# A change to a kernel

A Trainium2 kernel in raw Bass. Each change is traced through the code before it is run; then its result is given, and at the end why.

## The inputs

From the reference program:

~~~python
kernel_name = 'mk_cond_seq_d2_seqx_r4_1e7ce3'
~~~

The reference program's inputs, by name, type and shape:

~~~text
x: float32 [8, 256, 256]
cond_1024: float32 [8, 256]
mask_BxSxSx11_ik0: int32 [8, 256, 256, 11]
L0_cond_W_self: float32 [256, 512]
L0_cond_b_self: float32 [256]
L0_cond_w_bias: float32 [11]
L0_cond_b_bias: float32 []
L0_cond_Wq: float32 [2, 256, 256]
L0_cond_bq: float32 [2, 256]
L0_cond_Wk: float32 [2, 256, 256]
L0_cond_bk: float32 [2, 256]
L0_cond_Wout: float32 [2, 16, 16, 256]
L0_cond_bout: float32 [2, 256]
L1_cond_Wm: float32 [256, 1536]
L1_cond_bm: float32 [1536]
L1_cond_Lam_re: float32 [64]
L1_cond_Lam_im: float32 [64]
L1_cond_B_re: float32 [64, 256]
L1_cond_B_im: float32 [64, 256]
L1_cond_C_re: float32 [256, 64]
L1_cond_C_im: float32 [256, 64]
L1_cond_D_diag: float32 [256]
L1_cond_log_step: float32 [64]
L1_cond_Wc: float32 [256, 512]
L1_cond_bc: float32 [512]
L1_cond_W1: float32 [256, 1024]
L1_cond_b1: float32 [1024]
L1_cond_W2: float32 [1024, 256]
L1_cond_b2: float32 [256]
~~~

## The kernel

This version passes the check below. Parts that the changes do not touch are left out, as marked.

~~~python
from contextlib import ExitStack
import numpy as np
import concourse.bass as bass
from concourse import mybir
F32 = mybir.dt.float32
F32R = mybir.dt.float32r
I32 = mybir.dt.int32
ALU = mybir.AluOpType
ACT = mybir.ActivationFunctionType
AX_X = mybir.AxisListType.X
P = 128
B = 8
N = 256
F = 256
KT = F // P
NT = N // P
D = 2
H = 16
G = F // H
M = 20
L = 11
HM = H * M
HB = P // G
# ... lines 24 to 26 left out
COPIES = 8
EDGE = F // 4
KV = B * M
GB = 4
GR = GB * M
S = 64
FF = 4 * F
FT = FF // P
# ... lines 35 to 44 left out
SIN_SCALE = 6.2831845
C_ID = 0
C_BSEL = C_ID + P
C_KVSEL = C_BSEL + B
# ... lines 49 to 55 stand in the diff
C_END = C_VMASK + CHUNK_AT[NC]
def value_runs():
    runs = []
    for c in range(NC):
        m, d = c * P % M, c * P // HM
        if CHUNK_COLS[c] is None:
# ... lines 62 to 67 left out
def constants():
    c = np.zeros((P, C_END), np.float32)
    c[:, C_ID:C_ID + P] = np.eye(P)
    rep = c[:, C_REP:C_REP + D * HM].reshape(P, D, H, M)
    for d in range(D):
        for m in range(M):
            rep[64 * d + m, d, :, m] = 1
            rep[64 * d + M + m, d, :, m] = 1
    for n in range(NC):
        for r in range(P):
            d, h = divmod((n * P + r) // M, H)
            if CHUNK_COLS[n] is None:
                a = (h * G - (F - EDGE) + EDGE, h * G)[d]
            else:
                a = h * G - CHUNK_COLS[n][0]
            c[r, C_VMASK + CHUNK_AT[n] + a:C_VMASK + CHUNK_AT[n] + a + G] = 1
    for b in range(B):
        for r in (b, 32 + b):
            c[r, C_BSEL + b] = 1
            c[r, C_KVSEL + b * M:C_KVSEL + (b + 1) * M] = 1
    c[:, C_TIME:C_TIME + N] = np.arange(N)
    c[:S, C_SIGN] = -1
# ... lines 90 to 95 stand in the diff
    with ctx:
        def sb(name, shape, dt=F32):
            return ctx.enter_context(nc.sbuf_tensor(name, shape, dt))
        def sem(name):
            return ctx.enter_context(nc.semaphore(name))
        def f32(ap):
# ... lines 102 to 108 stand in the diff
        wk, wq, wout = (stage[:, k].rearrange("p (k n) -> p k n", k=KT) for k in range(3))
        wself, wselfq = (stage[:, 3, k * KT * F:(k + 1) * KT * F].rearrange("p (k n) -> p k n", k=KT)
                         for k in range(2))
        w1 = stage[:, 0:2].rearrange("p a (b n) -> p (a b) n", n=FF)
        w2 = stage[:, 2:4].rearrange("p a (b n) -> p (a b) n", n=F)
# ... lines 114 to 121 stand in the diff
        late = sb("late", [P, KT * NMOD * P])
        wmod = late[:, :].rearrange("p (h k n) -> p (h k) n", h=2, k=KT)
        gl = late[:, FT * N:2 * FT * N].rearrange("p (k n) -> p k n", n=N)
        aT, cz, ffT, y2 = (late[:, 2 * k * N:(2 * k + 2) * N].rearrange("p (k n) -> p k n", n=N)
# ... lines 126 to 130 left out
        small = sb("small", [P, 2 * D * KT + NMOD + FT + 2 * KT])
        bq, bk, bmod, b12 = (small[:, a:b] for a, b in (
            (0, D * KT), (D * KT, 2 * D * KT), (2 * D * KT, 2 * D * KT + NMOD),
            (2 * D * KT + NMOD, 2 * D * KT + NMOD + FT + 2 * KT)))
# ... lines 135 to 144 stand in the diff
        lam = sb("lam", [P, 3])
        sc = sb("sc", [P, 40])
        sci = sb("sci", [P, 1], I32)
# ... lines 148 to 155 left out
        mod = sb("mod", [P, NMOD, B])
        par_a = sb("par_a", [P, B, 8])
        par_f = sb("par_f", [P, B, 8])
        pt = sb("pt", [P, 4, KT, B])
        xT = sb("xT", [P, KT, N])
        x = sb("x", [P, NT, F])
        adj = sb("adj", [P, NT * D * M, L], I32)
# ... lines 163 to 168 stand in the diff
        vbias = sb("vbias", [P, NT * D * M])
        masked = sb("masked", [P, NT * D * M])
        addv = sb("addv", [P, NT, D, M])
        addn = sb("addn", [P, NT, D, 64])
        addT = sb("addT", [P, NT, P], F32R)
        kbd = sb("kbd", [P, 2, D, KT, HB, M])
        vbd = sb("vbd", [P, CHUNK_AT[NC]])
        smax = sb("smax", [P, NT, D * H])
        soft = sb("soft", [P, NT, D * H, M])
# ... lines 178 to 203 left out
        sign = const[:, C_SIGN:C_SIGN + 1]
# ... lines 205 to 207 left out
        ps = ctx.enter_context(nc.psum_tensor("ps", [P, 8, 512], F32))
        ROWS, FEAT, SCORE, PROB, B6, B7 = 0, 1, 2, 4, 6, 7
        VO = PROB, B7
        sums_bank = lambda u: B7 if u == 1 else ROWS
        feat_bank = lambda u: B7 if u == 1 else FEAT
        query_bank = lambda u, d: (B7, SCORE + 1)[d] if u == 1 else ROWS + d
        def bank(n, *dims):
            size = int(np.prod(dims))
            return ps[:, n, 0:size] if len(dims) == 1 else ps[:, n, 0:size].rearrange(
                "p (a b) -> p a b", a=dims[0])
        s_bout = sem("bout_loaded")
        s_const, s_wselfq, s_rows, s_small, s_lam, s_bri, s_cri, s_wmod = (sem(n) for n in (
# ... lines 220 to 236 stand in the diff
            "s5_step", "turns_ready", "rot_ready", "bw_ready", "cw_ready", "bwt_ready", "bwt_copied"))
        tables_step, weights_step = sem("tables_step"), sem("weights_step")
        gelu_table = sem("gelu_table_loaded")
# ... lines 240 to 247 stand in the diff
            "counted", "label_weighed", "label_sums", "label_add", "add_ready", "addt_ready", "addt_copied"))
        kbd_ready, vbd_ready = [sem(f"kbd_ready_{k}") for k in range(2)], sem("vbd_ready")
        scored, maxed, shifted_s, exped, summed, inverted, probs_ready = (sem(n) for n in (
            "scored", "maxed", "shifted_ready", "exped", "summed", "inverted", "probs_ready"))
        pt_ready, pt_copied, attended, y_ready = (sem(n) for n in (
            "pt_ready", "pt_copied", "attended", "y_ready"))
        cur_a_s, cur_f_s, cur_g_s = sem("cur_a_ready"), sem("cur_f_ready"), sem("cur_g_ready")
        stats_s, mv_s, veps_s, rstd_s, mrs_s, ln_s, lnt_ready = ([sem(f"{n}_{k}") for k in range(2)] for n in (
            "stats_ready", "mean_var_ready", "var_eps_ready", "rstd_ready", "mean_rstd_ready", "ln_ready",
            "lnt_ready"))
        u_ready, gdu_ready, bu_ready, bu_turned, zin_s, z_s, cz_s, c_ready, a_ready, at_ready = (sem(n) for n in (
            "u_ready", "gdu_ready", "bu_ready", "bu_turned", "scan_input", "scanned", "scan_output",
            "c_ready", "a_ready", "at_ready"))
        z_turned = sem("z_turned")
        y2_ready, y2_copied, m_ready, m_hs, m_ls, h_ready, gelu_s, gl_hs, gl_ls = (sem(n) for n in (
            "y2_ready", "y2_copied", "m_ready", "m_h_ready", "m_l_ready", "h_ready", "gelu_done", "gelu_h_ready",
            "gelu_l_ready"))
        ff_ready, ff_copied, fft_ready, res_ready = (sem(n) for n in (
# ... lines 266 to 268 left out
        def waited(eng, signal, value):
            if not (isinstance(value, int) and value <= 0):
                eng.wait_ge(signal, value)
# ... lines 272 to 285 left out
        def _(sp):
            def load_xT(u):
                waited(sp, x_low, u)
                sp.dma_start(xT[:], dram["xT"][bass.ds(u, 1)].rearrange("b p k n -> (b p) k n")).then_inc(s_xT, 16)
            def load_adj(u):
                waited(sp, counted, u)
                waited(sp, label_floats, u)
                sp.dma_start(adj[:], dram["adj"][bass.ds(u, 1)].rearrange("b p t l -> (b p) t l")).then_inc(s_adj, 16)
            def load_x(u):
                waited(sp, y_ready, u)
                sp.dma_start(x[:], dram["x"][bass.ds(u, 1)].rearrange("b (t p) f -> p (b t) f", p=P)).then_inc(s_x, 16)
            def key_blocks(u):
                if u >= 2:
                    sp.wait_ge(scored, NT * (u - 1))
                for h in range(HB):
                    rows_h = slice(h * G, (h + 1) * G)
                    sp.dma_start(kbd[rows_h, u % 2, :, :, h, :],
                                 kh[rows_h, :, u * M:(u + 1) * M].rearrange("p (d k) m -> p d k m", d=D))                        .then_inc(kbd_ready[u % 2], 16)
            def value_rows(first, last, signal):
                values = dram["vo"].rearrange("b c m f -> (c m) b f")
                for m, col, at, wide in value_runs():
                    sp.dma_start(vo_rows[:, first:last, at:at + wide],
                                 values[m:m + P, first:last, col:col + wide]).then_inc(signal, 16)
            def copies_of_values(b):
                g, k = divmod(b, GB)
                sp.dma_start(dram["vo"][b].rearrange("c m f -> m c f"),
                             vo[k * M:(k + 1) * M, g].unsqueeze(1).broadcast_to([M, COPIES, D * F])).then_inc(vo_stored, 16)
            def store(u):
                sp.wait_ge(res_ready, GIVEN + u + 1)
                sp.dma_start(dram["out"][bass.ds(u, 1)].rearrange("b (t p) f -> p (b t) f", p=P), res[:])\
                    .then_inc(s_out, 16)
# ... lines 317 to 323 stand in the diff
            load_xT(0)
            sp.dma_start(const[:, 0:C_LATE], dram["const"][:, 0:C_LATE]).then_inc(s_const, 16)
            load("wq")
            load("wk")
            load_adj(0)
            load("wout")
            sp.dma_start(const[:, C_LATE:C_END], dram["const"][:, C_LATE:C_END]).then_inc(s_const_late, 16)
            load_xT(1)
# ... lines 332 to 354 stand in the diff
            load_adj(2)
            load_x(1)
            key_blocks(2)
# ... lines 358 to 360 left out
            for i in range(B - 4):
                key_blocks(i + 3)
# ... lines 363 to 366 left out
            key_blocks(B - 1)
            load_x(B - 1)
            for u in range(B - 4, B):
                store(u)
            sp.wait_ge(s_out, 16 * (GIVEN + B))
        @block.gpsimd
        def _(pool):
            step = stepper(pool, s5_step)
            def exp_steps(out, v, t):
# ... lines 376 to 378 left out
                step(pool.tensor_scalar(n, n, ROUND, None, ALU.subtract))
                step(pool.tensor_scalar(w, n, LN2_H, None, ALU.mult))
                step(pool.tensor_tensor(r, q, w, ALU.subtract))
                step(pool.tensor_scalar(w, n, LN2_L, None, ALU.mult))
                step(pool.tensor_tensor(r, r, w, ALU.subtract))
# ... lines 384 to 388 left out
            def x_parts(u):
                pool.wait_ge(x_high, u + 1)
                pool.tensor_tensor(x_l[:], xT[:], f32(x_h[:]), ALU.subtract).then_inc(x_low, 1)
            def label_weights(u):
                if u == 0:
                    pool.wait_ge(s_small, 16 * 2)
# ... lines 395 to 400 stand in the diff
                    pool.wait_ge(s_const_late, 16)
                if u <= 1:
                    pool.wait_ge((vo_first, vo_rest)[u], 16 * len(value_runs()))
                pool.tensor_tensor(vbd[:], vo_rows[:, u], const[:, C_VMASK:C_END], ALU.mult).then_inc(vbd_ready, 1)
            def probabilities(u, t):
                pool.wait_ge(inverted, NT * u + t + 1)
                pool.tensor_tensor(soft[:, t], soft[:, t], srec[:, t].unsqueeze(2).broadcast_to([P, D * H, M]),
# ... lines 408 to 415 left out
            def take_s5_params(u):
                if u == 0:
                    pool.wait_ge(params_step, 4)
                waited(pool, a_ready, KT * u)
                pool.tensor_copy(cur_a[:], par_a[:, bass.ds(u, 1), :].rearrange("p b k -> p (b k)"))\
                    .then_inc(cur_a_s, 1)
            def take_mlp_params(u):
                if u == 0:
                    pool.wait_ge(params_step, 11)
                waited(pool, m_ready, KT * u)
# ... lines 426 to 474 left out
            def input_scales():
# ... lines 476 to 479 left out
                step(pool.tensor_scalar(nr, nr, 1.0, None, ALU.subtract))
# ... lines 481 to 489 left out
                step(pool.tensor_tensor(ki, ki, e, ALU.subtract))
# ... lines 491 to 495 left out
            def low_part(name):
                whole, part_h, part_l = split[name]
                pool.wait_ge(high[name], 1)
                pool.tensor_tensor(part_l[:], whole[:], f32(part_h[:]), ALU.subtract).then_inc(low[name], 1)
            step(pool.memset(f32(ones_r[:]), 1.0), cleared)
# ... lines 501 to 503 left out
            lr, li, ls = lam[:, 0:1], lam[:, 1:2], lam[:, 2:3]
            dt, a, th, n, r, w = v(0), v(1), v(2), v(3), v(4), v(5)
            first_steps()
# ... lines 507 to 512 stand in the diff
            probabilities(0, 1)
            input_scales()
            take_s5_params(0)
# ... lines 516 to 520 left out
            low_part("w2")
# ... lines 522 to 526 left out
        def _(act):
            def tokens_high(u):
                act.wait_ge(s_xT, 16 * u + 16)
                waited(act, feat_ready, u)
                act.activation(x_h[:], xT[:], ACT.Copy).then_inc(x_high, 1)
            def label_float(u):
                act.wait_ge(s_adj, 16 * u + 16)
                waited(act, label_sums, u)
                act.activation(weighed[:], adj[:], ACT.Copy).then_inc(label_floats, 1)
            def features_high(u):
# ... lines 537 to 542 stand in the diff
                    waited(act, scored, NT * u)
                for k in range(KT):
                    act.activation(qT[:, d, k], bank(query_bank(u, d), KT, N)[:, k], ACT.Identity,
                                   bias=bq[:, d * KT + k:d * KT + k + 1]).then_inc(q_copied, 1)
            def additive(u):
                act.wait_ge(addt_ready, u + 1)
                act.activation(addT[:], bank(PROB + 1, NT, P), ACT.Copy).then_inc(addt_copied, 1)
# ... lines 550 to 552 left out
            def transposed(u, t):
                act.wait_ge(pt_ready, NT * u + t + 1)
                act.activation(pT[:, t], ps[:, PROB:PROB + 2].rearrange("p b n -> p (b n)")[:, 0:NC * P], ACT.Copy)\
                    .then_inc(pt_copied, 1)
            def s5_input(u):
                act.wait_ge(lnt_ready[0], u + 1)
                act.wait_ge(cur_a_s, u + 1)
                for k in range(KT):
                    act.activation(uT[:, k], bank(B6, KT, N)[:, k], ACT.Identity, bias=cur_a[:, 2 + k:3 + k],
                                   scale=cur_a[:, k:k + 1]).then_inc(u_ready, 1)
            def mlp_input(u):
                act.wait_ge(lnt_ready[1], u + 1)
                act.wait_ge(cur_f_s, u + 1)
                waited(act, m_ls, KT * u)
                waited(act, h_ready, FT // 2 * u)
                for k in range(KT):
                    act.activation(m_h[:, k], bank(B6, KT, N)[:, k], ACT.Identity, bias=cur_f[:, 2 + k:3 + k],
                                   scale=cur_f[:, k:k + 1]).then_inc(m_hs, 1)
                    act.activation(mt[:, k], bank(B6, KT, N)[:, k], ACT.Identity, bias=cur_f[:, 2 + k:3 + k],
                                   scale=cur_f[:, k:k + 1]).then_inc(m_ready, 1)
            def load_gelu_table(u):
                waited(act, gelu_table, u)
                act.activation(table_use[:], const[:, 0:1], ACT.Gelu_apprx_tanh).then_inc(gelu_table, 1)
            def gelus(u, q):
                if q == 0:
                    act.wait_ge(ff_ready, KT * (GIVEN + u))
                act.wait_ge(h_ready, FT // 2 * u + q + 1)
                for k in (2 * q, 2 * q + 1):
                    act.activation(gl[:, k], bank((PROB, B7)[q % 2], 2, N)[:, k % 2], ACT.Gelu_apprx_tanh,
                                   bias=b12[:, k:k + 1]).then_inc(gelu_s, 1)
                act.wait_ge(gelu_s, FT * u + 2 * q + 2)
                act.activation(gl_h[:, 2 * q:2 * q + 2], gl[:, 2 * q:2 * q + 2], ACT.Copy).then_inc(gl_hs, 1)
            def mlp_output(u):
                act.wait_ge(cur_g_s, u + 1)
                for k in range(KT):
                    act.wait_ge(ff_ready, KT * (GIVEN + u) + k + 1)
                    act.activation(ffT[:, k], ps[:, SCORE + k, 0:N], ACT.Identity, bias=cur_g[:, 2 + k:3 + k],
                                   scale=cur_g[:, k:k + 1]).then_inc(ff_copied, 1)
            def keep_y2(u):
                act.wait_ge(y2_ready, u + 1)
                act.wait_ge(res_ready, GIVEN + u)
                act.activation(y2_kept[:], y2[:], ACT.Copy).then_inc(y2_copied, 1)
# ... lines 595 to 600 stand in the diff
                queries(ua, 1)
                gelus(uc, 2)
                additive(ua)
                keep_y2(uc)
                gelus(uc, 3)
                if un is not None:
# ... lines 607 to 613 left out
                if un is not None:
# ... lines 615 to 625 left out
            def turn_c(uc):
                for q in range(FT // 2):
                    gelus(uc, q)
                keep_y2(uc)
                mlp_output(uc)
            def high_part(name):
# ... lines 632 to 640 stand in the diff
                    act.activation(bk4[:], bk, ACT.Copy, scale=0.25).then_inc(bk4_ready, 1)
                    act.wait_ge(bk4_ready, 1)
                act.wait_ge(kh_ready, d + 1)
                for k in range(KT):
                    act.activation(kh[:, d * KT + k], bank(SCORE + 1 + d, KT, KV)[:, k], ACT.Identity,
                                   bias=bk4[:, d * KT + k:d * KT + k + 1], scale=0.25).then_inc(kh_copied, 1)
# ... lines 647 to 650 left out
            def s5_weights():
                act.wait_ge(bwt_ready, 1)
                act.activation(bwT[:].rearrange("p k q -> p (k q)"), ps[:, PROB, 0:KT * P], ACT.Copy)\
                    .then_inc(bwt_copied, 1)
            act.dma_start(small[:], dram["small"]).then_inc(s_small, 16)
            act.dma_start(rows[:], dram["rows"]).then_inc(s_rows, 16)
            act.dma_start(cri[:], dram["c_ri"]).then_inc(s_cri, 16)
            act.dma_start(condT[:], dram["condT"]).then_inc(s_cond, 16)
            act.dma_start(wselfq[:], dram["wselfq"]).then_inc(s_wselfq, 16)
            tokens_high(0)
# ... lines 661 to 677 stand in the diff
            additive(0)
# ... lines 679 to 684 stand in the diff
            transposed(0, 1)
            additive(1)
            queries(1, 0)
# ... lines 688 to 694 left out
            high_part("w2")
# ... lines 696 to 701 left out
        def _(pe):
            def three(out, wh, wl, xh, xl, first, last):
                pe.matmul(out, wh, xh, start=first, stop=False, skip_group_check=True)
# ... lines 705 to 710 stand in the diff
                    pe.wait_ge(vo_copied, B // GB)
                if u >= 2:
                    pe.wait_ge(shifted_s, NT * u)
                for k in range(KT):
                    for part in (x_h, x_l):
                        last = pe.matmul(bank(sums_bank(u), N), ones_r[:], part[:, k], start=k == 0 and part is x_h,
                                         stop=k == KT - 1 and part is x_l)
                last.then_inc(row_sums, 1)
            def features(u):
                if u == 1:
                    pe.wait_ge(nz_ready, u + 1)
                if u >= 2:
                    pe.wait_ge(y_ready, u)
                for f in range(KT):
                    for k in range(KT):
                        cols = slice(f * P, (f + 1) * P)
                        three(bank(feat_bank(u), KT, N)[:, f], wself_h[:, k, cols], wself_l[:, k, cols], x_h[:, k],
                              x_l[:, k], f == 0 and k == 0, False)
            def condition_part(u):
                pe.wait_ge(nz_ready, u + 1)
                for f in range(KT):
                    last = pe.matmul(bank(feat_bank(u), KT, N)[:, f], qw[:, f * P:(f + 1) * P], nz[:], start=False,
                                     stop=f == KT - 1, skip_group_check=True)
                last.then_inc(feat_ready, 1)
            def queries(u, d):
                if u == 0 and d == 0:
                    pe.wait_ge(high["wq"], 1)
                    pe.wait_ge(low["wq"], 1)
                if d == 0:
# ... lines 740 to 745 stand in the diff
                        last = three(bank(query_bank(u, d), KT, N)[:, f], wq_h[:, k, cols], wq_l[:, k, cols],
                                     sf_h[:, k], sf_l[:, k], k == 0, k == KT - 1)
                last.then_inc(q_ready, 1)
            def additive(u):
# ... lines 750 to 752 left out
                waited(pe, pt_copied, NT * u)
                for t in range(NT):
                    last = pe.transpose(bank(PROB + 1, NT, P)[:, t], addn[:, t].rearrange("p d m -> p (d m)"), ident)
# ... lines 756 to 764 stand in the diff
                for d in range(D):
                    out = ps[:, (SCORE, ROWS)[t] + d, 0:HM]
                    pe.matmul(out, addT[:, t], rep_r[:, d], start=True, stop=False, skip_group_check=True)
                    for k in range(KT):
                        last = pe.matmul(out[:, k * HB * M:(k + 1) * HB * M], qT[:, d, k, rows_t],
                                         kbd[:, u % 2, d, k].rearrange("p h m -> p (h m)"), start=False,
                                         stop=k == KT - 1, skip_group_check=True)
                last.then_inc(scored, 1)
            def prob_transposes(u, t):
                if u == 0 and t == 0:
                    pe.wait_ge(vo_copied, 1)
                pe.wait_ge(probs_ready, NT * u + t + 1)
                waited(pe, pt_copied, NT * u + t)
                if t == 0:
                    waited(pe, gelu_s, FT * (u - 1) - 2)
                for c in range(NC):
                    last = pe.transpose(ps[:, PROB + c // 4, c % 4 * P:(c % 4 + 1) * P],
                                        soft[:, t].rearrange("p h m -> p (h m)")[:, c * P:(c + 1) * P], ident)
# ... lines 783 to 795 stand in the diff
                if t == 0:
                    pe.wait_ge(vbd_ready, u + 1)
                pe.wait_ge(pt_copied, NT * u + t + 1)
                for c in range(NC):
                    out, values = ps[:, FEAT, t * F:(t + 1) * F], vbd[:, CHUNK_AT[c]:CHUNK_AT[c + 1]]
                    if CHUNK_COLS[c] is None:
# ... lines 802 to 805 left out
                    last = pe.matmul(out, pT[:, t, c * P:(c + 1) * P], values, start=False,
                                     stop=t == NT - 1 and c == NC - 1, skip_group_check=True)
                if t == NT - 1:
                    last.then_inc(attended, 1)
            def ln_transposes(u, n):
                if u == 0 and n == 0:
                    pe.wait_ge(mod_copied, 1)
                if n == 0:
                    waited(pe, m_ready, KT * u)
                for t in range(NT):
                    pe.wait_ge(ln_s[n], NT * u + t + 1)
                    for k in range(KT):
                        last = pe.transpose(bank(B6, KT, N)[:, k, t * P:(t + 1) * P],
                                            ln[:, n, t, k * P:(k + 1) * P], ident)
                last.then_inc(lnt_ready[n], 1)
            def s5_in(u):
# ... lines 822 to 824 left out
                for k in range(KT):
                    last = pe.matmul(bank(B6, N), bwT[:, k], uT[:, k], start=k == 0, stop=k == KT - 1)
# ... lines 827 to 841 left out
            def mlp_up(u, q):
                if u == 0 and q == 0:
                    pe.wait_ge(vo_copied, B // GB)
                    pe.wait_ge(high["w1"], 1)
                    pe.wait_ge(low["w1"], 1)
# ... lines 847 to 851 left out
                if q >= 2:
                    pe.wait_ge(gelu_s, FT * u + 2 * q - 2)
                for j in range(2):
                    cols = slice((2 * q + j) * P, (2 * q + j + 1) * P)
# ... lines 856 to 859 left out
            def mlp_down(u, q, ua):
                if u == 0 and q == 0:
                    pe.wait_ge(high["w2"], 1)
                    pe.wait_ge(low["w2"], 1)
                if q == 0 and ua is not None:
                    pe.wait_ge(shifted_s, NT * ua + 1)
                pe.wait_ge(gl_hs, FT // 2 * u + q + 1)
                pe.wait_ge(gl_ls, FT // 2 * u + q + 1)
                for f in range(KT):
                    cols = slice(f * P, (f + 1) * P)
# ... lines 870 to 924 left out
            def turn_c(uc):
                for q in range(FT // 2):
                    mlp_up(uc, q)
                for q in range(FT // 2):
                    mlp_down(uc, q, None)
                mlp_transposes(uc)
            def modulations(first, last):
# ... lines 932 to 934 left out
                for j in range(first, last):
                    h, col = divmod(j * P, NMOD // 2 * P)
                    for k in range(KT):
                        done = pe.matmul(bank(B6, NMOD, B)[:, j], wmod[:, h * KT + k, col:col + P],
                                         condT[:, k, 0:B], start=k == 0, stop=k == KT - 1, skip_group_check=True)
                if last == NMOD:
                    done.then_inc(mod_ready, 1)
            def condition_rows():
                pe.wait_ge(s_cond, 16)
                pe.wait_ge(s_wselfq, 16)
                for k in range(KT):
                    pe.matmul(bank(B6, F), condT[:, k], wselfq[:, k], start=k == 0, stop=False)
                pe.wait_ge(s_rows, 16)
                pe.wait_ge(s_const, 16)
                pe.matmul(bank(B6, F), const[0:1, C_ROW:C_ROW + P], rows[:], start=False, stop=True)\
# ... lines 950 to 994 stand in the diff
                pe.wait_ge(pt_copied, NT)
                for k in range(KT):
                    last = pe.transpose(ps[:, PROB, k * P:(k + 1) * P], bw[:, k * P:(k + 1) * P], ident)
# ... lines 998 to 1043 left out
        def _(dve):
            def nonzero(u):
                dve.wait_ge(row_sums, u + 1)
                dve.tensor_scalar(nz[0:64], ps[0:64, sums_bank(u), 0:N], 0.0, const[0:64, bass.ds(u + C_BSEL, 1)],
                                  ALU.not_equal, ALU.mult).then_inc(nz_ready, 1)
            def features_low(u):
                dve.wait_ge(feat_h, u + 1)
                dve.tensor_tensor(sf_l[:], bank(feat_bank(u), KT, N), f32(sf_h[:]), ALU.subtract).then_inc(feat_l, 1)
# ... lines 1052 to 1054 left out
            def label_biases(u):
# ... lines 1056 to 1067 left out
                waited(dve, addt_ready, u)
                dve.tensor_copy(addn[:, :, :, 0:M].bitcast(F32R), addv[:]).then_inc(add_ready, 1)
                dve.wait_ge(add_ready, 2 * u + 1)
                dve.tensor_tensor(addn[:, :, :, M:2 * M].bitcast(F32R), addv[:], addn[:, :, :, 0:M],
                                  ALU.subtract).then_inc(add_ready, 1)
            def shift(u, t):
# ... lines 1074 to 1078 left out
                dve.tensor_tensor(soft[:, t].rearrange("p (d h) m -> p d h m", d=D), s,
                                  smax[:, t].rearrange("p (d h) -> p d h", d=D).unsqueeze(3)
                                  .broadcast_to([P, D, H, M]), ALU.subtract).then_inc(shifted_s, 1)
# ... lines 1082 to 1100 left out
            def normalize(u, n):
                v = (y, y2)[n]
                if u == 0 and n == 0:
                    dve.wait_ge(vo_stored, 16 * B)
                dve.wait_ge(mrs_s[n], u + 1)
                for t in range(NT):
                    dve.tensor_scalar(ln[:, n, t], v[:, t], rstd[:, n, t:t + 1], mrs[:, n, t:t + 1],
                                      ALU.mult, ALU.subtract).then_inc(ln_s[n], 1)
            def scan(u):
                dve.wait_ge(bu_ready, u + 1)
                dve.tensor_tensor(bu[:, 0], bank(B6, N), rot[:, 0], ALU.mult).then_inc(bu_turned, 1)
# ... lines 1112 to 1125 left out
                dve.tensor_tensor(cz, bu[:, 0], bu[:, 1], ALU.subtract).then_inc(cz_s, 1)
# ... lines 1127 to 1132 left out
            def s5_residual(u):
                dve.wait_ge(at_ready, u + 1)
                waited(dve, y2_copied, u)
                dve.tensor_tensor(y2[:], bank(B6, NT, F), y[:], ALU.add).then_inc(y2_ready, 1)
            def mlp_low(u):
                waited(dve, h_ready, FT // 2 * u)
                for k in range(KT):
                    dve.wait_ge(m_ready, KT * u + k + 1)
                    dve.tensor_tensor(m_l[:, k], mt[:, k], f32(m_h[:, k]), ALU.subtract).then_inc(m_ls, 1)
            def gelu_low(u, q):
                dve.wait_ge(gl_hs, FT // 2 * u + q + 1)
                two = slice(2 * q, 2 * q + 2)
                dve.tensor_tensor(gl_l[:, two], gl[:, two], f32(gl_h[:, two]), ALU.subtract).then_inc(gl_ls, 1)
            def result(u):
                dve.wait_ge(fft_ready, u + 1)
                dve.wait_ge(s_out, 16 * (GIVEN + u))
                dve.tensor_tensor(res[:], bank(B7, NT, F), y2_kept[:], ALU.add).then_inc(res_ready, 1)
# ... lines 1150 to 1192 left out
            def turn_c(uc):
                for q in range(FT // 2):
                    gelu_low(uc, q)
                result(uc)
            def low_part(name):
                whole, part_h, part_l = split[name]
                dve.wait_ge(high[name], 1)
                dve.tensor_tensor(part_l[:], whole[:], f32(part_h[:]), ALU.subtract).then_inc(low[name], 1)
            def x_parts(u):
                dve.wait_ge(x_high, u + 1)
                dve.tensor_tensor(x_l[:], xT[:], f32(x_h[:]), ALU.subtract).then_inc(x_low, 1)
            def condition_rows():
                dve.wait_ge(cond_ready, 1)
                dve.tensor_copy(qw[:], bank(B6, F)).then_inc(qw_ready, 1)
                dve.wait_ge(qw_ready, 1)
                for r in (32, 96):
                    dve.tensor_tensor(qw[r:r + 32], ps[r:r + 32, B6, 0:F], f32(qw[r:r + 32]), ALU.subtract)\
                        .then_inc(qw_ready, 1)
            def bias_rows():
                ones = const[64:P, C_BIASROW:C_BIASROW + 1]
                dve.wait_ge(s_const, 16)
                dve.tensor_copy(nz[64:P], ones.broadcast_to([64, N])).then_inc(nzkv_ready, 1)
                dve.tensor_copy(nzkv[64:P], ones.broadcast_to([64, KV])).then_inc(nzkv_ready, 1)
                dve.memset(f32(nz[0:64]), 0.0).then_inc(nzkv_ready, 1)
                dve.wait_ge(nzkv_ready, 3)
            def nonzero_keys():
                dve.wait_ge(kv_sums, 1)
# ... lines 1220 to 1235 stand in the diff
                dve.tensor_tensor(vo[:, g], ps[0:GR, VO[g], :], bout_rows[:], ALU.add).then_inc(vo_copied, 1)
            def turn_tables():
                step = stepper(dve, tables_step)
                dve.wait_ge(turn_parts, 1)
                dve.wait_ge(s_const_late, 16)
                time = const[:, C_TIME:C_TIME + N]
                T = lambda k: tb[k]
                step(dve.tensor_scalar(T(0), time, fh, None, ALU.mult))
                step(dve.tensor_scalar(T(1), T(0), ROUND, ROUND, ALU.add, ALU.subtract))
                step(dve.tensor_tensor(T(0), T(0), T(1), ALU.subtract))
# ... lines 1246 to 1248 left out
                step(dve.tensor_scalar(T(1), T(0), ROUND, ROUND, ALU.add, ALU.subtract))
                step(dve.tensor_scalar(T(2), T(3), ROUND, ROUND, ALU.add, ALU.subtract))
                step(dve.tensor_tensor(T(4), T(3), T(2), ALU.subtract), turns)
                step(dve.tensor_tensor(T(5), T(0), T(1), ALU.subtract), turns)
            step = stepper(dve, params_step)
            weight_step = stepper(dve, weights_step)
            def all_mods():
                dve.wait_ge(mod_ready, 1)
                dve.tensor_tensor(mod[:], bank(B6, NMOD, B), bmod.unsqueeze(2).broadcast_to([P, NMOD, B]), ALU.add)\
# ... lines 1258 to 1263 left out
            per_feature = lambda j: b12[:, j:j + KT].unsqueeze(2).broadcast_to([P, KT, B])
            def s5_params():
# ... lines 1266 to 1269 left out
                step(dve.tensor_tensor(pa[3], gate_a, per_feature(FT + KT), ALU.mult))
            def mlp_params():
# ... lines 1272 to 1277 left out
                step(dve.tensor_tensor(pf[3], gate_f, per_feature(FT), ALU.mult))
# ... lines 1279 to 1284 left out
            def s5_out_weights():
                dve.wait_ge(s_cri, 16)
                weight_step(dve.tensor_scalar(cw[:], cri[:], sign, -2.0, ALU.mult, ALU.mult), cw_ready)
# ... lines 1288 to 1310 stand in the diff
            shift(0, 0)
            nonzero(1)
            shift(0, 1)
# ... lines 1314 to 1337 left out
            low_part("w1")
# ... lines 1339 to 1343 left out
def kernel(x, cond_1024, mask_BxSxSx11_ik0, L0_cond_W_self, L0_cond_b_self, L0_cond_w_bias, L0_cond_b_bias,
# ... lines 1345 to 1391 left out
    dram = {n[3:]: nc.dram_tensor(n, a.shape, mybir.dt.from_np(a.dtype), kind="ExternalInput").ap()
            for n, a in arrays.items()}
    dram["out"] = nc.dram_tensor("out", (B, N, F), F32, kind="ExternalOutput").ap()
    dram["vo"] = nc.dram_tensor("vo", (B, COPIES, M, D * F), F32, kind="Internal").ap()
    build(nc, dram)
    return run_bass_kernel_spmd(nc, [arrays], core_ids=[0]).results[0]["out"]
~~~

## The check

Each version is built for the chip and then run in the instruction-level simulator with its race detector on. The run must end, and the outputs must be finite and agree with the reference within bounds. A version can fail by a data race, a semaphore race, a deadlock, NaN or inf, wrong values, a read of memory that it has not written, or a refusal by the build. The simulator fills memory that was never written with NaN and refuses most reads of bytes that still belong to an earlier tile.

## Change 1, to the kernel above

~~~diff
--- before.py
+++ after.py
@@ -49,7 +49,8 @@
 C_SIGN = C_KVSEL + KV
 C_ROW = C_SIGN + 1
 C_BIASROW = C_ROW + P
-C_LATE = C_BIASROW + 1
+C_HEAD = C_BIASROW + 1
+C_LATE = C_HEAD + HB
 C_TIME = C_LATE
 C_REP = C_TIME + N
 C_VMASK = C_REP + D * HM
@@ -90,6 +91,8 @@
     c[S:, C_SIGN] = 1
     c[0, C_ROW + 64] = c[0, C_ROW + 96] = 1
     c[64, C_BIASROW] = c[96, C_BIASROW] = 1
+    for h in range(HB):
+        c[h * G:(h + 1) * G, C_HEAD + h] = 1
     return c
 def build(nc, dram):
     ctx = ExitStack()
@@ -102,7 +105,6 @@
             return ap.bitcast(F32)
         const = sb("const", [P, C_END])
         ident = const[:, C_ID:C_ID + P]
-        ident_r = sb("ident_r", [P, P], F32R)
         rep_r = sb("rep_r", [P, D, HM], F32R)
         ones_r = sb("ones_r", [P, P], F32R)
         stage = sb("stage", [P, 4, KT * D * F])
@@ -114,8 +116,6 @@
         wself_h, wself_l = sb("wself_h", [P, KT, F], F32R), sb("wself_l", [P, KT, F], F32R)
         wq_h, wq_l = sb("wq_h", [P, KT, D * F], F32R), sb("wq_l", [P, KT, D * F], F32R)
         gl_h, gl_l = sb("gl_h", [P, FT, N], F32R), sb("gl_l", [P, FT, N], F32R)
-        wk_h, wk_l, wout_h, wout_l = (g[:, k * FT // 2:(k + 1) * FT // 2].rearrange("p (k a) n -> p k (a n)", k=KT)
-                                      for g in (gl_h, gl_l) for k in range(2))
         w1_h, w1_l = sb("w1_h", [P, KT, FF], F32R), sb("w1_l", [P, KT, FF], F32R)
         w2_h, w2_l = sb("w2_h", [P, FT, F], F32R), sb("w2_l", [P, FT, F], F32R)
         NMOD = 8 * KT
@@ -135,10 +135,9 @@
         lbias = sb("lbias", [P, L + 1])
         wbias, bbias = lbias[:, 0:L], lbias[:, L:L + 1]
         xkv = sb("xkv", [P, KT, KV])
-        xkv_h, xkv_l = sb("xkv_h", [P, KT, KV], F32R), sb("xkv_l", [P, KT, KV], F32R)
         nzkv = sb("nzkv", [P, KV], F32R)
         qw = sb("qw", [P, F], F32R)
-        skv_h, skv_l = sb("skv_h", [P, KT, KV], F32R), sb("skv_l", [P, KT, KV], F32R)
+        skv = sb("skv", [P, KT, KV])
         bk4 = sb("bk4", [P, D * KT])
         kh = sb("kh", [P, D * KT, KV])
         vo_rows = sb("vo_rows", [P, B, CHUNK_AT[NC]])
@@ -163,6 +162,7 @@
         x_h, x_l = sb("x_h", [P, KT, N], F32R), sb("x_l", [P, KT, N], F32R)
         nz = sb("nz", [P, N], F32R)
         sf_h, sf_l = sb("sf_h", [P, KT, N], F32R), sb("sf_l", [P, KT, N], F32R)
+        sf = sb("sf", [P, KT, N])
         qT = sb("qT", [P, D, KT, N])
         count = sb("count", [P, NT * D * M])
         weighed = sb("weighed", [P, NT * D * M, L])
@@ -220,17 +220,18 @@
             "const_loaded", "wselfq_loaded", "rows_loaded", "small_loaded", "lam_loaded", "b_loaded",
             "c_loaded", "wmod_loaded"))
         s_cond, s_const_late = sem("cond_loaded"), sem("const_late_loaded")
-        split = {"wself": (wself, wself_h, wself_l), "xkv": (xkv, xkv_h, xkv_l), "wk": (wk, wk_h, wk_l),
-                 "wq": (wq, wq_h, wq_l), "wout": (wout, wout_h, wout_l), "w1": (w1, w1_h, w1_l),
+        split = {"wself": (wself, wself_h, wself_l), "wq": (wq, wq_h, wq_l), "w1": (w1, w1_h, w1_l),
                  "w2": (w2, w2_h, w2_l)}
-        loaded, high, low = ({n: sem(n + end) for n in split} for end in ("_loaded", "_high", "_low"))
+        whole = {"xkv": xkv, "wk": wk, "wout": wout, **{n: parts[0] for n, parts in split.items()}}
+        high, low = ({n: sem(n + end) for n in split} for end in ("_high", "_low"))
+        loaded = {n: sem(n + "_loaded") for n in whole}
         cleared, consts_r, cond_ready, qw_ready, kv_sums, nzkv_ready = (sem(n) for n in (
             "cleared", "consts_rounded", "cond_part_ready", "qw_ready", "kv_sums", "nzkv_ready"))
-        skv_ready, skv_hs, skv_ls, kh_ready, kh_copied = (sem(n) for n in (
-            "skv_ready", "skv_h_ready", "skv_l_ready", "kh_ready", "kh_copied"))
+        skv_ready, skv_copied, kh_ready, kh_copied = (sem(n) for n in (
+            "skv_ready", "skv_copied", "kh_ready", "kh_copied"))
         vo_ready, vo_copied, vo_stored, vo_first, vo_rest = (sem(n) for n in (
             "vo_ready", "vo_copied", "vo_stored", "vo_rows_first", "vo_rows_rest"))
-        own_added = sem("own_added")
+        own_added, own_blocks = sem("own_added"), sem("own_blocks_ready")
         kbd_cleared, bk4_ready = sem("kbd_cleared"), sem("bk4_ready")
         mod_ready, mod_copied, params_step = sem("mod_ready"), sem("mod_copied"), sem("params_ready")
         s5_step, turns, rot_ready, bw_ready, cw_ready, bwt_ready, bwt_copied = (sem(n) for n in (
@@ -240,8 +241,8 @@
         turn_parts, b_scales = sem("turn_parts_ready"), sem("b_scales_ready")
         s_xT, s_x, s_adj, s_out = (sem(n) for n in ("xT_loaded", "x_loaded", "adj_loaded", "out_stored"))
         x_high, x_low = sem("x_high"), sem("x_low")
-        row_sums, nz_ready, feat_ready, feat_h, feat_l = (sem(n) for n in (
-            "row_sums", "nz_ready", "feat_ready", "feat_h_ready", "feat_l_ready"))
+        row_sums, nz_ready, feat_ready, feat_h, feat_l, feat_full = (sem(n) for n in (
+            "row_sums", "nz_ready", "feat_ready", "feat_h_ready", "feat_l_ready", "feat_full_ready"))
         q_ready, q_copied = sem("q_ready"), sem("q_copied")
         label_floats = sem("label_floats")
         counted, label_weighed, label_sums, label_add, add_ready, addt_ready, addt_copied = (sem(n) for n in (
@@ -317,7 +318,7 @@
             for signal, count in ((ff_copied, KT), (ff_ready, KT), (res_ready, 1), (s_out, 16)):
                 sp.sem_inc(signal, GIVEN * count)
             def load(name):
-                sp.dma_start(split[name][0][:], dram[name]).then_inc(loaded[name], 16)
+                sp.dma_start(whole[name][:], dram[name]).then_inc(loaded[name], 16)
             sp.dma_start(lam[:], dram["lam"]).then_inc(s_lam, 16)
             load("wself")
             load("xkv")
@@ -332,23 +333,23 @@
             sp.dma_start(late[:], dram["wmod"]).then_inc(s_wmod, 16)
             load_x(0)
             load_adj(1)
+            sp.wait_ge(vo_copied, 1)
+            copies_of_values(0)
             sp.wait_ge(kbd_cleared, 1)
             sp.wait_ge(kh_copied, D * KT)
-            key_blocks(0)
-            sp.wait_ge(vo_copied, 1)
-            copies_of_values(0)
+            key_blocks(1)
             sp.wait_ge(vo_stored, 16)
             value_rows(0, 1, vo_first)
-            sp.wait_ge(low["wk"], 1)
+            sp.wait_ge(kh_ready, D)
             sp.wait_ge(low["wq"], 1)
             load("w1")
-            sp.wait_ge(low["wout"], 1)
-            sp.wait_ge(cond_ready, 1)
+            sp.wait_ge(low["wself"], 1)
+            sp.wait_ge(skv_ready, 1)
+            sp.wait_ge(vo_ready, B // GB)
             load("w2")
             sp.wait_ge(vo_copied, B // GB)
             for b in range(1, B):
                 copies_of_values(b)
-            key_blocks(1)
             load_xT(2)
             sp.wait_ge(vo_stored, 16 * B)
             value_rows(1, B, vo_rest)
@@ -395,6 +396,13 @@
                 pool.wait_ge(label_floats, u + 1)
                 pool.tensor_tensor(weighed[:], weighed[:], wbias[:].unsqueeze(1).broadcast_to([P, NT * D * M, L]),
                                    ALU.mult).then_inc(label_weighed, 1)
+            def key_blocks(u):
+                pool.wait_ge(s_const, 16)
+                pool.wait_ge(kh_copied, D * KT)
+                own = const[:, C_HEAD:C_HEAD + HB].unsqueeze(1).unsqueeze(3).broadcast_to([P, D * KT, HB, M])
+                pool.tensor_tensor(kbd[:, u].rearrange("p d k h m -> p (d k) h m"),
+                                   kh[:, :, u * M:(u + 1) * M].unsqueeze(2).broadcast_to([P, D * KT, HB, M]), own,
+                                   ALU.mult).then_inc(own_blocks, 1)
             def value_blocks(u):
                 waited(pool, attended, u)
                 if u == 0:
@@ -507,6 +515,7 @@
             angles()
             step_sizes()
             label_weights(0)
+            key_blocks(0)
             label_weights(1)
             value_blocks(0)
             probabilities(0, 0)
@@ -537,6 +546,10 @@
                 waited(act, own_added, u)
                 act.wait_ge(feat_ready, u + 1)
                 act.activation(sf_h[:], bank(feat_bank(u), KT, N), ACT.Copy).then_inc(feat_h, 1)
+            def features_full(u):
+                waited(act, own_added, u)
+                act.wait_ge(feat_l, u + 1)
+                act.activation(sf[:], bank(feat_bank(u), KT, N), ACT.Copy).then_inc(feat_full, 1)
             def queries(u, d):
                 act.wait_ge(q_ready, D * u + d + 1)
                 if d == 0:
@@ -595,6 +608,7 @@
             def turn(un, ua, ub, uc):
                 features_high(ua)
                 gelus(uc, 0)
+                features_full(ua)
                 queries(ua, 0)
                 gelus(uc, 1)
                 s5_input(ub)
@@ -632,9 +646,9 @@
                 whole, part_h, _ = split[name]
                 act.wait_ge(loaded[name], 16)
                 act.activation(part_h[:], whole[:], ACT.Copy).then_inc(high[name], 1)
-            def own_keys_high():
+            def own_keys():
                 act.wait_ge(skv_ready, 1)
-                act.activation(skv_h[:], bank(SCORE, KT, KV), ACT.Copy).then_inc(skv_hs, 1)
+                act.activation(skv[:], bank(SCORE, KT, KV), ACT.Copy).then_inc(skv_copied, 1)
             def keys(d):
                 if d == 0:
                     act.wait_ge(s_small, 16 * 2)
@@ -661,17 +675,15 @@
             act.dma_start(bri[:], dram["b_ri"]).then_inc(s_bri, 16)
             act.dma_start(lbias[:], dram["lbias"].broadcast_to([P, L + 1])).then_inc(s_small, 16)
             high_part("wself")
-            high_part("xkv")
             high_part("wq")
             label_float(0)
-            high_part("wk")
-            own_keys_high()
+            own_keys()
             act.dma_start(bout_rows[:], dram["bout"].broadcast_to([GR, D * F])).then_inc(s_bout, 16)
-            high_part("wout")
             features_high(0)
             tokens_high(1)
             keys(0)
             keys(1)
+            features_full(0)
             queries(0, 0)
             label_float(1)
             queries(0, 1)
@@ -679,6 +691,7 @@
             exponentials(0, 0)
             features_high(1)
             exponentials(0, 1)
+            features_full(1)
             high_part("w1")
             transposed(0, 0)
             turn_tables()
@@ -705,6 +718,9 @@
                 pe.matmul(out, wh, xl, start=False, stop=False, skip_group_check=True)
                 return pe.matmul(out, wl, xh, start=False, stop=last, skip_group_check=True)
             def rowsums(u):
+                if u == 0:
+                    pe.wait_ge(high["wself"], 1)
+                    pe.wait_ge(low["wself"], 1)
                 pe.wait_ge(x_high, u + 1)
                 pe.wait_ge(x_low, u + 1)
                 if u == 1:
@@ -740,6 +756,8 @@
                     pe.wait_ge(feat_h, u + 1)
                     pe.wait_ge(feat_l, u + 1)
                     waited(pe, scored, NT * u)
+                if d == 1:
+                    pe.wait_ge(feat_full, u + 1)
                 for f in range(KT):
                     cols = slice(d * F + f * P, d * F + (f + 1) * P)
                     for k in range(KT):
@@ -756,9 +774,11 @@
                 last.then_inc(addt_ready, 1)
             def scores(u, t):
                 if u == 0:
-                    pe.wait_ge(consts_r, 2)
+                    pe.wait_ge(consts_r, 1)
+                if t == 0 and u == 0:
+                    pe.wait_ge(own_blocks, 1)
                 if t == 0:
-                    pe.wait_ge(kbd_ready[u % 2], 16 * HB * (u // 2 + 1))
+                    waited(pe, kbd_ready[u % 2], 16 * HB * ((u + 1) // 2))
                     pe.wait_ge(q_copied, D * KT * (u + 1))
                     pe.wait_ge(addt_copied, u + 1)
                 rows_t = slice(t * P, (t + 1) * P)
@@ -783,13 +803,12 @@
                 last.then_inc(pt_ready, 1)
             def own_features(u):
                 pe.wait_ge(shifted_s, NT * u + NT)
+                pe.wait_ge(feat_full, u + 1)
                 for t in range(NT):
                     rows_t = slice(t * P, (t + 1) * P)
                     for k in range(KT):
-                        out = ps[:, FEAT, t * F + k * P:t * F + (k + 1) * P]
-                        pe.matmul(out, sf_h[:, k, rows_t], ident_r[:], start=t == 0 and k == 0, stop=False,
-                                  skip_group_check=True)
-                        last = pe.matmul(out, sf_l[:, k, rows_t], ident_r[:], start=False, stop=False,
+                        last = pe.matmul(ps[:, FEAT, t * F + k * P:t * F + (k + 1) * P], sf[:, k, rows_t], ident,
+                                         start=t == 0 and k == 0, stop=False, is_transpose=True,
                                          skip_group_check=True)
                 last.then_inc(own_added, 1)
             def attend(u, t):
@@ -950,45 +969,38 @@
                     .then_inc(cond_ready, 1)
             def key_sums():
                 pe.wait_ge(cleared, 1)
-                pe.wait_ge(high["xkv"], 1)
-                pe.wait_ge(low["xkv"], 1)
+                pe.wait_ge(loaded["xkv"], 16)
                 for k in range(KT):
-                    for part in (xkv_h, xkv_l):
-                        last = pe.matmul(bank(B7, KV), ones_r[:], part[:, k], start=k == 0 and part is xkv_h,
-                                         stop=k == KT - 1 and part is xkv_l)
+                    last = pe.matmul(bank(B7, KV), f32(ones_r[:]), xkv[:, k], start=k == 0, stop=k == KT - 1)
                 last.then_inc(kv_sums, 1)
             def key_features():
-                pe.wait_ge(high["wself"], 1)
-                pe.wait_ge(low["wself"], 1)
+                pe.wait_ge(loaded["wself"], 16)
                 for f in range(KT):
                     out, cols = bank(SCORE, KT, KV)[:, f], slice(f * P, (f + 1) * P)
                     for k in range(KT):
-                        three(out, wself_h[:, k, cols], wself_l[:, k, cols], xkv_h[:, k], xkv_l[:, k], k == 0, False)
+                        pe.matmul(out, wself[:, k, cols], xkv[:, k], start=k == 0, stop=False, skip_group_check=True)
                     if f == 0:
                         pe.wait_ge(qw_ready, 3)
                         pe.wait_ge(nzkv_ready, 4)
                     last = pe.matmul(out, qw[:, cols], nzkv[:], start=False, stop=True, skip_group_check=True)
                 last.then_inc(skv_ready, 1)
             def keys(d):
-                pe.wait_ge(high["wk"], 1)
-                pe.wait_ge(low["wk"], 1)
-                pe.wait_ge(skv_hs, 1)
-                pe.wait_ge(skv_ls, 1)
+                pe.wait_ge(loaded["wk"], 16)
+                pe.wait_ge(skv_copied, 1)
                 for f in range(KT):
                     cols = slice(d * F + f * P, d * F + (f + 1) * P)
                     for k in range(KT):
-                        last = three(bank(SCORE + 1 + d, KT, KV)[:, f], wk_h[:, k, cols], wk_l[:, k, cols],
-                                     skv_h[:, k], skv_l[:, k], k == 0, k == KT - 1)
+                        last = pe.matmul(bank(SCORE + 1 + d, KT, KV)[:, f], wk[:, k, cols], skv[:, k], start=k == 0,
+                                         stop=k == KT - 1, skip_group_check=True)
                 last.then_inc(kh_ready, 1)
             def values(g):
-                pe.wait_ge(high["wout"], 1)
-                pe.wait_ge(low["wout"], 1)
+                pe.wait_ge(loaded["wout"], 16)
                 if g == 0:
                     pe.wait_ge(kh_copied, D * KT)
                 out, keys_of = ps[0:GR, VO[g], :], slice(g * GR, (g + 1) * GR)
                 for k in range(KT):
-                    last = three(out, skv_h[:, k, keys_of], skv_l[:, k, keys_of], wout_h[:, k], wout_l[:, k], k == 0,
-                                 k == KT - 1)
+                    last = pe.matmul(out, skv[:, k, keys_of], wout[:, k], start=k == 0, stop=k == KT - 1,
+                                     skip_group_check=True)
                 last.then_inc(vo_ready, 1)
             def s5_weights():
                 pe.wait_ge(bw_ready, 1)
@@ -1220,16 +1232,10 @@
                 dve.scalar_tensor_tensor(out=nzkv[0:64], in0=ps[0:64, B7, 0:KV], scalar=0.0,
                                          in1=const[0:64, C_KVSEL:C_KVSEL + KV], op0=ALU.not_equal, op1=ALU.mult)\
                     .then_inc(nzkv_ready, 1)
-            def own_constants():
-                dve.wait_ge(s_const, 16)
-                dve.tensor_copy(ident_r[:], ident).then_inc(consts_r, 1)
             def label_constants():
                 dve.wait_ge(s_const_late, 16)
                 dve.tensor_copy(rep_r[:].rearrange("p d k -> p (d k)"), const[:, C_REP:C_REP + D * HM])\
                     .then_inc(consts_r, 1)
-            def own_keys_low():
-                dve.wait_ge(skv_hs, 1)
-                dve.tensor_tensor(skv_l[:], bank(SCORE, KT, KV), f32(skv_h[:]), ALU.subtract).then_inc(skv_ls, 1)
             def values(g):
                 dve.wait_ge(s_bout, 16)
                 dve.wait_ge(vo_ready, g + 1)
@@ -1288,23 +1294,18 @@
             def signed_sines():
                 dve.wait_ge(rot_ready, 2)
                 weight_step(dve.tensor_scalar(turn_sin[:], rot[:, 1], sign, None, ALU.mult))
-            dve.memset(kbd[:], 0.0).then_inc(kbd_cleared, 1)
-            low_part("xkv")
+            dve.memset(kbd[:, 1], 0.0).then_inc(kbd_cleared, 1)
             x_parts(0)
             low_part("wself")
             bias_rows()
             condition_rows()
-            own_constants()
             nonzero_keys()
             label_counts(0)
             low_part("wq")
-            low_part("wk")
-            own_keys_low()
             nonzero(0)
             features_low(0)
             label_constants()
             label_biases(0)
-            low_part("wout")
             values(0)
             values(1)
             x_parts(1)
~~~

### Trace

1. Hunks in order.
   - Constants: `C_HEAD` of `HB` columns before `C_LATE`, filled 0/1 per head.
   - Buffers: `ident_r`, `wk_h/l`, `wout_h/l`, `xkv_h/l`, `skv_h/l` go; `skv` and `sf` arrive.
   - Semaphores: `skv_copied`, `own_blocks`, `feat_full` are new; `skv_hs`, `skv_ls` go; `loaded` is built from `whole`.
   - SP: `key_blocks(0)` goes, `key_blocks(1)` moves up, the waits before `load("w1")` and `load("w2")` change.
   - Pool: `key_blocks(0)` writes `kbd[:, 0]`.
   - ACT: `own_keys`, `features_full`; three `high_part` calls go.
   - PE: fp32 matmuls for keys and values, new waits in `rowsums`, `queries`, `scores`, and `own_features` by `is_transpose`.
   - DVE: memset of slot 1 only; `own_constants`, `own_keys_low` and three `low_part` calls go.

2. Space per partition. Removed: 512 (`ident_r`) + 2560 (`xkv_h/l`) + 2560 (`skv_h/l`) = 5632 bytes. Added: 1280 (`skv`) + 2048 (`sf`) + 32 = 3360. Usage falls.

3. Are the head columns loaded before Pool reads them? `C_LATE = C_HEAD + HB`, so the first load of `const[:, 0:C_LATE]` covers them, and Pool waits `s_const` 16. HB = 8 and G = 16, so rows 16h to 16h+15 hold 1 in column h. The old DMA put `kh[rows_h]` in block h, so the product places the same data.

4. Is slot 0 fully written without its memset? The output is [128, 4, 8, 20], all of `kbd[:, 0]`, with `kh` and `own` broadcast to the same shape. All three operands are in SBUF, legal for GpSimd. Off-diagonal blocks are finite times 0. `key_blocks(2)` by DMA later rewrites only the diagonal, after `scored` 2, which follows `own_blocks`; the zeros remain.

5. Counts in `kbd_ready`. u=0: threshold 0, skipped, `own_blocks` 1 instead. u=1: slot 1, 128. u=2: slot 0, 128 x (3//2) = 128, the first DMA into that slot. u=3: 256. u=7: 128 x 4 = 512, slot 1 having had u=1,3,5,7. All agree. `consts_r` now has one increment, and `scores` waits 1.

6. Stage overlays. `w1` covers `wk` and `wq`. SP waits `kh_ready` D=2, both PE key passes over `wk`, and `low["wq"]`, which follows `high["wq"]`. `w2` covers `wout`, `wself` and `wselfq`. `vo_ready` 2 closes `wout`; `skv_ready` plus `low["wself"]` close `wself`. What of `wselfq`, whose `cond_ready` wait is gone? `key_features` waits `qw_ready` 3, which DVE raises after `cond_ready`, so `skv_ready` implies it.

7. Key path on PE. `key_sums` reads `f32(ones_r[:])` after `cleared` 1 and `xkv` after its load. `skv` is written by ACT after `skv_ready` and read after `skv_copied`. `values` has no such wait, but its g=0 wait on `kh_copied` 4 implies `keys`, which has one. The split weights `wself_h/l`, no longer waited for in `key_features`, are waited for in `rowsums(0)`. The PE call list is left out; the passing use of `nz` has sums precede the condition part of the same features.

8. Could the new Pool or SP position deadlock? Pool's `key_blocks(0)` waits `kh_copied` 4, raised by ACT `keys`, which needs `skv`, whose chain uses only `cleared` from Pool. `label_weights(0)`, which DVE needs for `label_biases(0)`, stays in front. SP now waits `vo_copied` 1 before `key_blocks(1)`; DVE `values(0)` needs `s_bout` and `vo_ready`, neither behind that SP wait. `scores(0, ...)` no longer depends on SP. No cycle.

9. `own_features`: four fp32 transposes into FEAT, at columns 0, 128, 256, 384, `start` on the first only. The skill's PSUM page says `first_mm` clears the bank's bits and an fp32 transpose does set them. The other three meet clear bits and overwrite; `attend` with `start=False` then adds. The operand order, data first and `ident` second, gives in.T @ identity, and input and output are both fp32. `sf` is waited for through `feat_full`; its overwrite is held by `own_added` u.

10. `features_full` reads `feat_bank(u)`. Collision with DVE: it waits `feat_l`, so the DVE read is over. With PE at u=0: `queries(0,0)` writes bank 0; `queries(0,1)` writes bank 1 = FEAT and waits `feat_full` 1. For u >= 2 the same.

11. At u=1 the banks differ: `feat_bank(1)` is B7 and `query_bank(1, 0)` is also B7, while `feat_full` is waited for only at d=1. Does something else hold `queries(1,0)` back? Its printed waits are `feat_h` 2, `feat_l` 2 and `scored` 2. None implies `features_full(1)`, which ACT issues after `exponentials(0,1)`. A cover exists if PE has passed a wait for `pt_copied` >= 1: `transposed(0,0)` follows `features_full(1)` on ACT, a strict FIFO. `additive(1)` on PE waits `pt_copied` 2, and ACT handles `additive(1)` before `queries(1,0)`. If PE issues them in that order, the write to B7 is ordered. The PE calls are in lines left out, so this remains open rather than closed.

12. Deadlock from `feat_full` in the turn: ACT runs `features_high(ua)`, `gelus(uc, 0)`, `features_full(ua)`. PE must issue `mlp_up(uc, 0)` before `queries(ua, 1)`. ACT's order of draining (gelu 0, query 0, gelu 1, query 1) matches an interleaved PE, but that list is also left out. In the prologue, `features_full(1)` waits `own_added` 1, already required by `features_high(1)`, and `own_features(0)` needs, of `feat_full`, only 1. No printed cycle.

13. Weighing. Numerics improve with full fp32 products, the counts agree, and overlays are guarded. The riskiest new access is ACT's read of B7 in `features_full(1)` against PE's `queries(1,0)`; the most likely closing line is `waited(pe, pt_copied, NT * u)` in `additive(1)`, if PE follows ACT's order. Failing that, a data race in B7 would be met first. The forecast is a pass with that doubt.

Verdict before the run: it passes the check (chance of passing: 64 in 100).

### Result

The version failed with a data race.

~~~text
PsumBankConflict: PSUM bank conflict (core 0): PE WRITE(ps) and the earlier Activation READ(ps) both use PSUM bank 7, partitions 0-31, and nothing orders them: the earlier instruction is Activation instruction #31 and engine PE is only synchronized with Activation instructions through #29.
Prior Instruction I-667 : ACT Activation wait:S[feat_l_ready]>=2 out=[dt.float32@sf_set:[[512, 128], [1, 512]]] in=[dt.float32@ps_set+3584:[[4096, 128], [1, 512]], 0, 1, 0] func=ActivationFunctionType.Copy  update:S[feat_full_ready]++1
Current Instruction I-1383 :  PE Matmult wait:S[scored]>=2 out=[dt.float32@ps_set+3584:[[4096, 128], [1, 256]]] in=[dt.float32r@sf_h_set:[[512, 128], [1, 256]], dt.float32r@wq_h_set:[[1024, 128], [1, 128]]] start_tensor_calc=True stop_tensor_calc=False tile_size=(128, 128) tile_position=(0, 0) 
~~~

## Trying a fix

Step 11 found this: PE instruction I-1383, behind `scored` 2, is the first matmul of `queries(1, 0)` into bank 7; I-667, raising `feat_full`, is `features_full(1)` reading it. PE knows ACT only through #29, not #31, so the possible `pt_copied` cover is absent.

~~~diff
--- before.py
+++ after.py
@@ -757,5 +757,5 @@
                     pe.wait_ge(feat_l, u + 1)
                     waited(pe, scored, NT * u)
-                if d == 1:
+                if d == 1 or u == 1:
                     pe.wait_ge(feat_full, u + 1)
                 for f in range(KT):
~~~

`queries(1, 0)` now waits `feat_full` 2 before overwriting B7. `features_full(1)` needs `own_added` 1 and `feat_l` 2, which the existing waits already imply, and follows `exponentials(0, 1)`, which likely needs only the scores that `scored` 2 covers. A cycle is unlikely. No count or space changes; the wait at d=1 is merely redundant for u=1. The remaining risk is a fault of the change that the first one hid in the turns. Chance of passing: 82 in 100.

The patched version passed the check.

The run confirms that the added wait at `u == 1`, d=0 closes the race and that no deadlock or other fault shows in the simulator; the patched version was not run on a chip. It cures the fault. The wait also puts `queries(1, 0)` behind `exponentials(0, 1)`, because ACT issues `features_full(1)` after it. What `exponentials` waits for was a guess at left-out lines, marked "likely".

## Why change 1 failed

The rule, from the code: a query bank may be overwritten only after every reader of the features in it. The guard `if d == 1:` fits the trips where d=1 writes the feature bank, and misses u=1, where d=0 does. Before the change, the readers were `features_high` and `features_low`, both covered by `feat_h` and `feat_l`.

The kernel could also go wrong on the chip. The PSUM page of the Trainium skill says a TensorE write and a ScalarE access to one bank and quadrant collide, with wrong reads; if PE is early without overlap, `sf` takes query sums. How often either happens was not measured.

The trace in hindsight. Step 11 noted that no printed wait in `queries(1, 0)` implies `features_full(1)`. It left the point open, but offered a cover that rests on an order of PE calls in left-out lines: "ACT handles `additive(1)` before `queries(1,0)`".

That order is of ACT's copies. It does not bind PE, which may issue the query matmuls before the additive transposes and let ACT drain them in the other order. The run shows that PE had passed no wait that implies the read.

Step 13 turned an open race into a forecast of a pass. The printed lambdas, tabulated for u=0, 1, 2, already show that `d == 1` matches the shared bank everywhere except u=1, a sign that the guard was written for the general case only. The patched version adds that one case. Step 10's banks for u=0 and u>=2 are right, and the recounts in steps 2 and 5 hold. Step 8 goes too far in saying that `scores(0, ...)` no longer depends on SP: it waits for `own_blocks`, and Pool raises that only after `s_const` 16, which an SP load raises. What is gone is its wait for SP's key block DMAs; this had no part in the fault.

To carry over. When a change adds a reader to a PSUM bank chosen by a function of the trip, tabulate reader and next writer for each special trip and check that the writer has passed the new wait, or one that implies it, before its first write to the shared bank. The order in which another engine drains results orders the writer only through a wait that the writer has passed.
